# A change to a kernel

A Trainium2 kernel in raw Bass. Each change is traced through the code before it is run; then its result is given, and at the end why.

## The inputs

The reference program's inputs, by name, type and shape:

~~~text
L0_attn_u: float32 [2, 2048, 128]
L0_attn_in_proj_w: float32 [642, 128]
L0_attn_conv_w: float32 [384, 4]
L0_attn_conv_b: float32 [384]
L0_attn_conv_w_bw: float32 [384, 4]
L0_attn_conv_b_bw: float32 [384]
L0_attn_dt_bias: float32 [2]
L0_attn_dt_bias_bw: float32 [2]
L0_attn_A_log: float32 [2]
L0_attn_A_b_log: float32 [2]
L0_attn_D: float32 [2]
L0_attn_D_b: float32 [2]
L0_attn_norm_w: float32 [256]
L0_attn_out_proj_w: float32 [128, 256]
L0_ffn_gate_w: float32 [8, 128]
L0_ffn_gate_b: float32 [8]
L0_ffn_expert_bias: float32 [8]
L0_ffn_w1: float32 [8, 128, 512]
L0_ffn_b1: float32 [8, 512]
L0_ffn_w2: float32 [8, 512, 128]
L0_ffn_b2: float32 [8, 128]
L0_c: float32 [2, 128]
L0_wmod: float32 [128, 768]
~~~

## The kernel

This version passes the check below. Parts that the changes do not touch are left out, as marked.

~~~python
from contextlib import ExitStack
import numpy as np
import concourse.bass as bass
from concourse import mybir
F32 = mybir.dt.float32
BF16 = mybir.dt.bfloat16
ALU = mybir.AluOpType
ACT = mybir.ActivationFunctionType
AX_X = mybir.AxisListType.X
P = 128
B, L, DM = 2, 2048, 128
NH, HD, NS = 2, 128, 64
DI = NH * HD
KC = 4
HALO = KC - 1
NE, FF = 8, 512
EPS = 1e-5
TPB = L // P
BT = 4
BLK = BT * P
NBLK = TPB // BT
NG = 3
STEPS = 2 * NBLK
CHUNKS = STEPS * BT
# ... lines 25 to 28 left out
NTOK = B * L
REGION_BITS = 13
REGION = 1 << REGION_BITS
assert REGION >= NTOK + 2 * P
NSLOT = NTOK // P + NE - 1
ROW = 2 * DM + 4
# ... lines 35 to 37 left out
B2K = 96
NSTEP = B * STEPS
# ... lines 40 to 45 stand in the diff
    b, s = divmod(S, STEPS)
    return (b, 1, NBLK - 1 - s) if s < NBLK else (b, 0, s - NBLK)
# ... lines 48 to 65 left out
    return NBLK * b - 1 if s == 0 and b >= 1 else None
# ... lines 67 to 86 stand in the diff
        nxt = b + 1 if b + 1 < B else None
        for j in range(BT):
# ... lines 89 to 104 left out
            if A1 is not None and j == 3:
                yield ("z", A1, 1)
            if g1 is not None and j == 3:
                yield ("h2", g1)
# ... lines 109 to 120 stand in the diff
        yield key
USE = {}
for _key in side_order():
    USE[_key] = len(USE)
def build(nc, u, w_xbc, w_zdt, conv_w, conv_b, dt_bias, a_log, d_skip, norm_w, w_out, gate_w, gate_b,
          w1, w2, b2, c_t, wmod, out):
    ctx = ExitStack()
    with ctx:
        def sb(name, shape, dt=F32):
            return ctx.enter_context(nc.sbuf_tensor(name, shape, dt))
        def sem(name):
            return ctx.enter_context(nc.semaphore(name))
        bank = [ctx.enter_context(nc.psum_tensor(f"bank{i}", [P, 512], F32)) for i in range(8)]
        NQ = 2 * NH * TPB
        W = NH * TPB
# ... lines 136 to 141 left out
        dsk = sb("dsk", [P, 2 * NH])
        nw = sb("nw", [P, NH])
        won = sb("won", [P, B, NH, DM])
        gw = sb("gw", [P, NE])
        gbias = sb("gbias", [P, 2, NE])
        gb_sum = sb("gb_sum", [P, NE])
# ... lines 148 to 151 left out
        ident = sb("ident", [P, P])
# ... lines 153 to 156 left out
        ones = sb("ones", [P, P])
        skip = sb("skip", [P, 2 * NH, P])
        b2p = sb("b2p", [B2K, NE, DM], BF16)
        b2one = sb("b2one", [B2K, P], BF16)
        padrow = sb("padrow", [P, ROW])
        pcol = sb("pcol", [P, 1])
        mhalf = sb("mhalf", [P, 2 * TPB])
        pick = sb("pick", [3 * NH * TPB, TPB, P], BF16)
# ... lines 165 to 171 left out
        RAW = sb("raw", [P, NG * RAWW])
        raw = RAW[:, :].rearrange("p (g c) -> p g c", g=NG)
# ... lines 174 to 176 left out
        YZB = yzb[:, :, :].rearrange("p t c -> p (t c)")
        wm = YZB[:, 0:6 * DM]
        wo = YZB[:, 6 * DM:8 * DM].rearrange("p (h c) -> p h c", h=NH)
# ... lines 180 to 187 left out
        biasb = sb("biasb", [P, 2 * NH, TPB])
        ab = sb("ab", [P, 2 * NH, TPB])
        aneg = sb("aneg", [P, 2 * NH])
        sp = sb("sp", [P, 8, NQ])
        dtv = sb("dtv", [P, B, NQ])
        av = sb("av", [P, B, NQ])
        etab = sb("etab", [P, B, 2, NQ])
        wB = sb("wB", [P, B, NQ])
        etot = sb("etot", [P, B, 2, TPB])
# ... lines 197 to 203 stand in the diff
        bc = sb("bc", [P, 2, BLK])
# ... lines 205 to 219 left out
        rows = sb("rows", [P, RB * BT, ROW])
# ... lines 221 to 236 left out
        s_win = sem("s_win")
        s_small = sem("s_small")
        s_wf = sem("s_wf")
        s_b2in = sem("s_b2in")
# ... lines 241 to 246 stand in the diff
        s_modc = sem("s_modc")
        s_row = sem("s_row")
        s_scaled = sem("s_scaled")
# ... lines 250 to 254 left out
        s_free = [sem(f"s_free{k}") for k in range(2)]
# ... lines 256 to 258 left out
        s_rstd = sem("s_rstd")
        s_xn = sem("s_xn")
        s_zt = sem("s_zt")
        s_dve = sem("s_dve")
        s_spe = sem("s_spe")
        s_a = sem("s_a")
        s_wB = sem("s_wB")
        s_rep = sem("s_rep")
        s_split = sem("s_split")
        s_eparts = sem("s_eparts")
# ... lines 269 to 309 left out
        s_pad = sem("s_pad")
# ... lines 311 to 354 left out
        SPARE = NE * REGION - P
        SPARE = NE * REGION - P
        routed = nc.dram_tensor("routed_rows", (NE * REGION, ROW), F32, kind="Internal").ap()
        def hold(eng, signal, value):
            eng.wait_ge(signal, value)
        def hold_dma(eng, signal, value):
            eng.wait_ge(signal, value)
            eng.sem_inc(s_held, 1)
# ... lines 363 to 368 left out
        def side(u):
            return bank[6 + u % 2]
# ... lines 371 to 376 left out
        def wait_full(eng, u):
            eng.wait_ge(s_full[u % 2], u // 2 + 1)
        def wait_free(eng, u):
            eng.wait_ge(s_free[u % 2], u // 2 + 1)
        def take(eng, u):
            if u >= 2:
# ... lines 383 to 390 stand in the diff
            u_rows = u.rearrange("b (t p) d -> p (b t) d", p=P)
            h = TPB // 2
# ... lines 393 to 398 left out
            sp_.dma_start(wx[:, :], w_xbc).then_inc(s_win, 16)
# ... lines 400 to 443 left out
        def _(pool):
            n = [0]
            def link(ins):
                n[0] += 1
                ins.then_inc(s_const, 1)
                hold(pool, s_const, n[0])
            def const(ins):
                n[0] += 1
                ins.then_inc(s_const, 1)
# ... lines 453 to 459 stand in the diff
                pool.tensor_scalar(ve[:, :], mv[:, :, 1], EPS, 1.0, ALU.add, ALU.mult).then_inc(s_ve, 1)
                hold(pool, s_ve, A + 1)
                pool.tensor_tensor(rstd[:, :], ve[:, :], mhalf[:, 0:BT], ALU.pow).then_inc(s_rstd, 1)
            for d in range(2):
                sgn = 1 - 2 * d
                const(pool.affine_select(out=incl[:, d, :], in_=ones[:, :], compare_op=ALU.is_ge, fill=0.0, base=0,
                                         pattern=[[sgn, P]], channel_multiplier=-sgn))
                const(pool.affine_select(out=strict[:, d, :], in_=ones[:, :], compare_op=ALU.is_gt, fill=0.0, base=0,
                                         pattern=[[-sgn, P]], channel_multiplier=sgn))
            reciprocal_deviation(0)
            for d in range(2):
                sgn = 1 - 2 * d
                const(pool.affine_select(out=negm[:, d], in_=negm[:, d], compare_op=ALU.is_ge,
# ... lines 473 to 492 stand in the diff
                done = HALO * S + HALO - 1 - k
                if S > 0 or k < HALO - 1:
                    hold(pool, s_tapb, done)
# ... lines 496 to 500 left out
                pool.tensor_tensor(accb[:, :], accb[:, :], prod[:, :], ALU.add).then_inc(s_tapb, 1)
            def raw_bc_there(S):
                b, d, blk = step_of(S)
                hold(pool, s_scaled, 1)
                hold(pool, s_fill0, NFILL0 - 1)
                wait_free(pool, USE["raw", NBLK * b + NBLK - 1 - blk, 2])
            raw_bc_there(0)
# ... lines 508 to 513 stand in the diff
                            allow_small_or_imprecise_dtypes=True))
            const(pool.iota(pcol[:, :], pattern=[[0, 1]], base=0, channel_multiplier=1,
                            allow_small_or_imprecise_dtypes=True))
            const(pool.iota(region0[:, :], pattern=[[REGION, NE]], base=0, channel_multiplier=0,
                            allow_small_or_imprecise_dtypes=True))
# ... lines 519 to 530 stand in the diff
                    last = pool.tensor_scalar(lseg[:, Q % LA, h, :], strict[:, d, :],
                                              av[:, b, col(d, h, t)], 1.0, ALU.mult, ALU.mult)
                last.then_inc(s_L, 1)
            nrn = [0]
            def norms(b, d, t0, t1, squares):
                hold(pool, s_sq, squares)
                nrn[0] += 1
                pool.tensor_scalar(rt[:, t0:t1], ssq[:, b, d, t0:t1], 0.25 / DI, EPS, ALU.mult,
                                   ALU.add).then_inc(s_rt, 1)
# ... lines 540 to 604 left out
            for Q in range(NCH):
# ... lines 606 to 608 left out
                nxt = b + 1 if b + 1 < B else None
# ... lines 610 to 630 left out
                if j == 3 and g2 is not None:
# ... lines 632 to 637 stand in the diff
            scatter(LASTG - 2)
# ... lines 639 to 656 left out
            def put(s):
                hold(pool, s_ob, s + 1)
                hold(pool, s_tok, s + 1)
                pool.indirect_dma_start(out_rows, bass.IndirectOffsetOnAxis(ap=tok[:, s % 4, :].bitcast(mybir.dt.uint32), axis=0),
                                        ob[:, s % 4, :], None, bounds_check=NTOK - 1, oob_is_err=False).then_inc(s_out[s % 4], 16)
# ... lines 662 to 666 left out
            for k in range(4):
# ... lines 668 to 673 stand in the diff
                b, i = divmod(A, NBLK)
# ... lines 675 to 681 stand in the diff
            def keep_raw(A, g):
                b, i = divmod(A, NBLK)
                u = USE["raw", A, g]
                c0 = at_raw(b, NBLK - 1 - i)
                wait_full(act, u)
                act.activation(raw[:, g, c0:c0 + BLK], side(u)[:, :], ACT.Copy).then_inc(s_free[u % 2], 1)
            def tanh_z(A, m):
                u = USE["z", A, m]
                k = 2 * A + m
                wait_full(act, u)
# ... lines 692 to 710 stand in the diff
                if S >= 1:
                    act.wait_ge(s_bc, S)
                act.activation(accb[:, :], raw[:, NH, at_raw(b, k):at_raw(b, k) + BLK], ACT.Identity,
                               bias=cb[:, d, NH:NG], scale=cw[:, d, NH, KC - 1:KC]).then_inc(s_tap0b, 1)
            def tap0_x(S, g):
                b, d, k = step_of(S)
                X = NH * S + g
                wait_free(act, USE["raw", NBLK * b + NBLK - 1 - k, g])
# ... lines 719 to 727 left out
            def tanh_x(S, g):
                if S >= 2:
                    act.wait_ge(s_sg, BT * (S - 1))
                act.wait_ge(s_tap, HALO * (NH * S + g + 1))
                act.activation(cx[:, S % 2, g, :], bank[1][:, :], ACT.Tanh).then_inc(s_th, 1)
            def two_c(S):
# ... lines 734 to 736 left out
                act.activation(cc[0:NS, S % 2, :], bc[NS:2 * NS, S % 2, :], ACT.Copy)
                act.activation(cc[NS:2 * NS, S % 2, :], bc[NS:2 * NS, S % 2, :], ACT.Copy).then_inc(s_cc, 1)
# ... lines 739 to 746 stand in the diff
                for h in range(NH):
                    last = act.activation(bs[:, Q % TM, h, h, :], bank[0][:, DI:DI + NS], ACT.Copy,
                                          scale=wB[:, b, col(d, h, t)])
# ... lines 750 to 765 left out
            def forward(g):
                b, i = divmod(g, NBLK)
                act.wait_ge(s_rn, b * (NBLK + 1) + i + 2)
                for j in range(BT):
                    last = act.activation(yzf[:, g % 2, j, :], yzf[:, g % 2, j, :], ACT.Copy,
                                          scale=rn[:, b, 0, BT * i + j:BT * i + j + 1])
                last.then_inc(s_y1, 1)
            def out_T(g, m):
# ... lines 774 to 777 left out
                act.activation(yT[:, 2 * m:2 * m + 2, :], side(u)[:, :].rearrange("p (j c) -> p j c", j=2),
                               ACT.Copy).then_inc(s_free[u % 2], 1)
            def second_T(g):
# ... lines 781 to 784 left out
                act.activation(h2c[:, :, :], side(u)[:, :].rearrange("p (j c) -> p j c", j=BT),
                               ACT.Copy).then_inc(s_free[u % 2], 1)
            act.wait_ge(s_small, NSMALL)
# ... lines 788 to 822 stand in the diff
                    tanh_bc(1)
# ... lines 824 to 843 left out
            for Q in range(NCH):
# ... lines 845 to 866 left out
                if A1 is not None and j == 3:
                    tanh_z(A1, 1)
                if g1 is not None and j == 3:
                    second_T(g1)
# ... lines 871 to 882 stand in the diff
            out_T(LASTG, 1)
# ... lines 884 to 886 left out
            def rows_T(s):
# ... lines 888 to 890 left out
                act.activation(hTs[:, s % 2, :], bank[s % 2][:, 0:P], ACT.Copy).then_inc(s_eTc, 1)
# ... lines 892 to 908 left out
        def _(pe):
            def turn(A):
                u = USE["xT", A]
                take(pe, u)
                for j in range(BT):
# ... lines 914 to 946 stand in the diff
            def project(A, g):
                u = USE["raw", A, g]
                take(pe, u)
                wait_free(pe, USE["xT", A])
                pe.matmul(side(u)[:, :], wx[:, g * P:(g + 1) * P], hT[:, NBLK - 1 - A % NBLK, :],
                          start=True, stop=True).then_inc(s_full[u % 2], 1)
            def project_z(A, m):
                u = USE["z", A, m]
                take(pe, u)
                for j in range(2):
                    c0 = (2 * m + j) * P
                    last = pe.matmul(side(u)[:, j * DI:(j + 1) * DI], hT[:, NBLK - 1 - A % NBLK, c0:c0 + P], wz[:, 0:DI],
                                     start=True, stop=True)
                last.then_inc(s_full[u % 2], 1)
            def prepare(Q):
                b, d, t = chunk_of(Q)
                S, j = divmod(Q, BT)
                c0 = (t % BT) * P
                tx, sg = bank[0], bank[2 + Q % 2]
# ... lines 966 to 973 stand in the diff
                    pe.transpose(tx[:, h * HD:(h + 1) * HD], cx[:, S % 2, h, c0:c0 + P], ident[:, :])
                pe.transpose(tx[:, DI:DI + NS], bc[0:NS, S % 2, c0:c0 + P], ident[0:NS, 0:NS]).then_inc(s_tx, 1)
                if Q >= 2:
# ... lines 977 to 983 stand in the diff
                for h in range(NH):
                    last = pe.matmul(sg[:, h * P:(h + 1) * P], lseg[:, Q % LA, h, :], incl[:, d, :],
# ... lines 986 to 1063 left out
                last = pe.matmul(bank[0][:, m * B:(m + 1) * B], wm[:, m * DM:(m + 1) * DM], csil[:, :], start=True, stop=True)
# ... lines 1065 to 1091 stand in the diff
                A, A1, g, g1, g2 = proj_at(S), gate_at(S), out_at(S, 0), out_at(S, 1), out_at(S, 2)
                nxt = b + 1 if b + 1 < B else None
# ... lines 1094 to 1112 left out
                if A1 is not None and j == 3:
                    project_z(A1, 1)
                if g1 is not None and j == 3:
                    h2_turn(g1)
# ... lines 1117 to 1128 stand in the diff
            ranks(LASTG - 2)
# ... lines 1130 to 1184 left out
        def _(dve):
            def fill0(ins):
                ins.then_inc(s_fill0, 1)
# ... lines 1188 to 1196 stand in the diff
            fill0(dve.memset(biasb[:, :, :], 0.0))
# ... lines 1198 to 1202 left out
            def stats(A):
                b, i = divmod(A, NBLK)
                k = NBLK - 1 - i
                dve.wait_ge(s_x[2 * b + k // 2], 16)
                if A >= 1:
                    dve.wait_ge(s_xn, BT * A)
                for j in range(BT):
                    dve.bn_stats(stat[:, j, :], xs[:, b * TPB + k * BT + j, :]).then_inc(s_st, 1)
                if A >= 1:
                    dve.wait_ge(s_rstd, A)
                for j in range(BT):
                    dve.wait_ge(s_st, BT * A + j + 1)
                    last = dve.bn_aggr(mv[:, j, :], stat[:, j, :])
                last.then_inc(s_mv, 1)
            def normed(A):
                b, i = divmod(A, NBLK)
                k = NBLK - 1 - i
                dve.wait_ge(s_rstd, A + 1)
                dve.wait_ge(s_mv, A + 1)
                if A >= 1:
                    wait_free(dve, USE["xT", A - 1])
                for j in range(BT):
                    dve.tensor_scalar(xn[:, j, :], xs[:, b * TPB + k * BT + j, :], mv[:, j, 0:1], rstd[:, j:j + 1],
                                      ALU.subtract, ALU.mult).then_inc(s_xn, 1)
            def gate_z(A, m):
# ... lines 1228 to 1230 left out
                t0 = at_zs(b, (NBLK - 1 - i) * BT + 2 * m)
                dve.wait_ge(s_zt, k + 1)
                dve.scalar_tensor_tensor(out=zs[:, t0:t0 + 2, :].rearrange("p t c -> p (t c)"), in0=zt[:, :],
                                         scalar=1.0, in1=side(u)[:, :], op0=ALU.add,
                                         op1=ALU.mult).then_inc(s_free[u % 2], 1)
            NL = 6
            cnt = [0]
            def link(ins):
# ... lines 1239 to 1296 stand in the diff
                c0 = at_raw(b, blk) + (k - HALO) * (1 - 2 * d)
                if k == HALO - 1:
                    dve.wait_ge(s_tap0, X + 1)
                else:
                    dve.wait_ge(s_tap, HALO * X + HALO - 1 - k)
                dve.scalar_tensor_tensor(out=bank[1][:, :], in0=raw[:, g, c0:c0 + BLK],
                                         scalar=cw[:, d, g, k:k + 1], in1=bank[1][:, :],
                                         op0=ALU.mult, op1=ALU.add).then_inc(s_tap, 1)
            def taps_x(S, g):
                for k in (2, 1, 0):
                    tap_x(S, g, k)
            def gate_x(S, g):
                dve.wait_ge(s_th, NH * S + g + 1)
                dve.scalar_tensor_tensor(out=cx[:, S % 2, g, :], in0=cx[:, S % 2, g, :], scalar=1.0,
                                         in1=bank[1][:, :], op0=ALU.add, op1=ALU.mult).then_inc(s_gx, 1)
            def gate_bc(S):
                dve.wait_ge(s_thb, S + 1)
                dve.scalar_tensor_tensor(out=bc[:, S % 2, :], in0=bc[:, S % 2, :], scalar=1.0, in1=accb[:, :],
                                         op0=ALU.add, op1=ALU.mult).then_inc(s_bc, 1)
            def mix(Q):
                b, d, t = chunk_of(Q)
                sg = bank[2 + Q % 2]
                c0 = (t % BT) * P
# ... lines 1320 to 1327 stand in the diff
                    dve.scalar_tensor_tensor(out=ms[:, Q % 2, h, :], in0=es[:, Q % 2, h, :],
                                             scalar=dtv[:, b, col(d, h, t)], in1=sg[:, DI:DI + P],
                                             op0=ALU.mult, op1=ALU.mult)
                dve.tensor_tensor(cs[:, Q % 2, :], cc[:, (Q // BT) % 2, c0:c0 + P], sg[:, DI + P:DI + 2 * P],
                                  ALU.mult).then_inc(s_m, 1)
# ... lines 1333 to 1461 left out
            stats(0)
            dve.wait_ge(s_pmod, 1)
# ... lines 1464 to 1510 stand in the diff
                        tap_x(1, 0, 2)
# ... lines 1512 to 1538 left out
            for Q in range(NCH):
# ... lines 1540 to 1542 left out
                nxt = b + 1 if b + 1 < B else None
                if Q + 1 < NCH:
                    mix(Q + 1)
                conv_a(S, j)
# ... lines 1547 to 1552 stand in the diff
                    dve.wait_ge(s_b2, 10)
                    dve.wait_ge(s_gate, 1)
                    dve.memset(rows[:, :, 2 * DM:], 0.0).then_inc(s_tail, 1)
                if S == STEPS and j == 2:
                    p0 = at_raw(1, 0)
                    dve.memset(raw[:, :, p0 - HALO:p0], 0.0).then_inc(s_halo, 1)
# ... lines 1559 to 1570 left out
                if nxt is not None:
                    if (s, j) in STAT_AT:
# ... lines 1573 to 1588 stand in the diff
            place(LASTG - 2)
# ... lines 1590 to 1701 left out
~~~

## The check

Each version is built for the chip and then run in the instruction-level simulator with its race detector on. The run must end, and the outputs must be finite and agree with the reference within bounds. A version can fail by a data race, a semaphore race, a deadlock, NaN or inf, wrong values, a read of memory that it has not written, or a refusal by the build. The simulator fills memory that was never written with NaN and refuses most reads of bytes that still belong to an earlier tile.

## Change 1, to the kernel above

~~~diff
--- before.py
+++ after.py
@@ -40,6 +40,10 @@
 NCH = B * CHUNKS
 RB = 3
 LA = 3
+HALF = TPB // 2
+PIECES = ((0, HALF, TPB, ((1, HALF, TPB),)), (0, 0, HALF, ((0, 0, TPB), (1, 0, HALF))),
+          (1, 0, TPB, ((0, 0, TPB), (1, 0, TPB))))
+PIECE_AT = {0: 0, HALF: 1, CHUNKS: 2}
 TAILG = B * NBLK - 2
 POSR = 2 * NBLK - 2
 def step_of(S):
@@ -67,20 +71,18 @@
 TURN_AT = {(2, 3): 0, (3, 1): 1, (3, 3): 2, (4, 1): 3}
 NORM_AT = {(2, 2): 0, (3, 0): 1, (3, 2): 2, (4, 0): 3}
 STAT_AT = {(2, 1): 0, (2, 3): 1, (3, 1): 2, (3, 3): 3}
+def piece_of(Q):
+    return 0 if Q < HALF else 1 if Q < CHUNKS else 2
+def piece_steps():
+    return {("dt", 0, 0): 1, ("arg", 0, 0): 1, ("exp", 0, 1): 1, ("one", 0, 1): 1, ("log", 0, 2): 1, ("end", 0, 2): 1,
+            ("sums", 0, 3): 1, ("tables", 0, 3): 1, ("copies", 1, 0): 1, ("rows", 1, 1): 1, ("cut", 1, 1): 1,
+            ("dt", 4, 2): 2, ("arg", 4, 3): 2, ("exp", 5, 0): 2, ("one", 5, 1): 2, ("log", 5, 2): 2, ("end", 5, 3): 2,
+            ("sums", 6, 0): 2, ("tables", 6, 0): 2, ("copies", 6, 1): 2, ("rows", 6, 2): 2, ("cut", 6, 3): 2}
+PIECE = piece_steps()
 def side_order():
-    for A in (0, 1):
-        yield ("xT", A)
-    for g in (2, 0, 1):
-        yield ("raw", 0, g)
-    yield ("xT", 2)
-    for g in (2, 0, 1):
-        yield ("raw", 1, g)
-    yield ("xT", 3)
-    yield ("dt", 0)
-    for m in (0, 1):
-        yield ("z", 0, m)
-    yield ("pfx", 0)
-    yield ("erow", 0)
+    for key in (("xT", 0), ("raw", 0, 2), ("raw", 0, 0), ("xT", 1), ("raw", 0, 1), ("dt", 0), ("xT", 2),
+                ("raw", 1, 2), ("raw", 1, 0), ("raw", 1, 1), ("pfx", 0), ("xT", 3), ("erow", 0), ("z", 0, 0), ("z", 0, 1)):
+        yield key
     for S in range(NSTEP):
         A, A1, g, g1, g2 = proj_at(S), gate_at(S), out_at(S, 0), out_at(S, 1), out_at(S, 2)
         b, s = divmod(S, STEPS)
@@ -109,12 +111,9 @@
             if nxt is not None:
                 if (s, j) in TURN_AT:
                     yield ("xT", NBLK * nxt + TURN_AT[s, j])
-                if (s, j) == (4, 2):
-                    yield ("dt", nxt)
-                if (s, j) == (6, 0):
-                    yield ("pfx", nxt)
-                if (s, j) == (6, 2):
-                    yield ("erow", nxt)
+            for name, key in (("dt", "dt"), ("sums", "pfx"), ("rows", "erow")):
+                if (name, S, j) in PIECE:
+                    yield (key, PIECE[name, S, j])
     last = B * NBLK - 1
     for key in (("lg", last - 2), ("yT", last, 0), ("yT", last, 1), ("rk", last - 2), ("h2", last - 1), ("o", last),
                 ("lg", last - 1), ("rk", last - 1), ("h2", last), ("lg", last), ("rk", last)):
@@ -197,7 +196,8 @@
         e0rep = sb("e0rep", [P, 2, 3, W])
         er = sb("er", [3 * W, 2 * P])
         esplit = sb("esplit", [3 * W, 2, 2 * P], BF16)
-        eparts = sb("eparts", [3 * W, B, 2, P], BF16)
+        eparts = sb("eparts", [3 * W, len(PIECES), 2, P], BF16)
+        ident3 = sb("ident3", [3 * W, W])
         accb = sb("accb", [P, BLK])
         prod = sb("prod", [P, BLK])
         cx = sb("cx", [P, 2, NH, BLK])
@@ -241,6 +241,7 @@
         s_const = sem("s_const")
         s_fill0 = sem("s_fill0")
         s_csil = sem("s_csil")
+        s_pick = sem("s_pick")
         s_ab = sem("s_ab")
         s_csbc = sem("s_csbc")
         s_pmod = sem("s_pmod")
@@ -383,8 +384,8 @@
                 eng.wait_ge(s_free[u % 2], u // 2)
         out_rows = out.rearrange("b t d -> (b t) d")
         LASTG = B * NBLK - 1
-        NFILL0 = 7
-        NCONST = 18
+        NFILL0 = 6
+        NCONST = 17
         block = ctx.enter_context(nc.Block())
         @block.sync
         def _(sp_):
@@ -453,7 +454,9 @@
             link(pool.memset(ident[:, :], 0.0))
             link(pool.affine_select(out=ident[:, :], in_=ident[:, :], compare_op=ALU.not_equal, fill=1.0, base=0,
                                     pattern=[[-1, P]], channel_multiplier=1))
-            hold(pool, s_fill0, 4)
+            link(pool.tensor_tensor(ident3[:, :], ident[0:3 * W, 0:W], ident[0:3 * W, W:2 * W], ALU.add))
+            link(pool.tensor_tensor(ident3[:, :], ident3[:, :], ident[0:3 * W, 2 * W:3 * W], ALU.add))
+            hold(pool, s_fill0, 3)
             const(pool.tensor_copy(identb[:, :], ident[:, :]))
             def reciprocal_deviation(A):
                 hold(pool, s_mv, A + 1)
@@ -473,20 +476,11 @@
                                          fill=MASKED, base=0, pattern=[[0, NH], [sgn, P]], channel_multiplier=-sgn))
             reciprocal_deviation(1)
             hold(pool, s_small, NSMALL)
-            hold(pool, s_fill0, 6)
+            hold(pool, s_fill0, 5)
             for k in range(2 * NH):
                 last = pool.tensor_scalar(biasb[:, k, :], biasb[:, k, :], dtb[:, k:k + 1], 1.0, ALU.add, ALU.mult)
             link(last)
             reciprocal_deviation(2)
-            for c in range(3):
-                pv = pick[c * W:(c + 1) * W, :, :].rearrange("k t (h n) -> k t h n", h=NH)
-                for h in range(NH):
-                    last = pool.affine_select(out=pv[:, :, h, :], in_=pv[:, :, h, :], compare_op=ALU.not_equal, fill=1.0,
-                                              base=-h * TPB, pattern=[[-1, TPB], [0, NS]], channel_multiplier=1)
-                link(last)
-                if c == 0:
-                    reciprocal_deviation(3)
-                    hold(pool, s_rstd, NBLK)
             def taps_bc(S, k):
                 b, d, blk = step_of(S)
                 c0 = at_raw(b, blk) + (k - HALO) * (1 - 2 * d)
@@ -508,6 +502,8 @@
             taps_bc(0, 2)
             taps_bc(0, 1)
             taps_bc(0, 0)
+            reciprocal_deviation(3)
+            hold(pool, s_rstd, NBLK)
             const(pool.iota(rank8[:, :], pattern=[[-1, NE]], base=NE, channel_multiplier=0,
                             allow_small_or_imprecise_dtypes=True))
             const(pool.iota(ids[:, :], pattern=[[P, B * TPB]], base=0, channel_multiplier=1,
@@ -519,12 +515,10 @@
             link(pool.iota(nextrow[:, 0, :], pattern=[[REGION, NE]], base=0, channel_multiplier=0,
                            allow_small_or_imprecise_dtypes=True))
             assert n[0] == NCONST, n[0]
-            hold_dma(pool, s_fill0, NFILL0)
-            pool.dma_start(routed[SPARE:SPARE + P, :], padrow[:, :]).then_inc(s_pad, 16)
             def decay_rows(Q):
                 b, d, t = chunk_of(Q)
-                if Q % CHUNKS == 0:
-                    hold(pool, s_a, b + 1)
+                if Q in PIECE_AT:
+                    hold(pool, s_a, PIECE_AT[Q] + 1)
                 if Q >= LA:
                     hold(pool, s_sg, Q - LA + 1)
                 for h in range(NH):
@@ -632,6 +626,8 @@
                     scatter(g2)
                 if S == 3 and j == 2:
                     cut_b2()
+                    hold_dma(pool, s_fill0, NFILL0)
+                    pool.dma_start(routed[SPARE:SPARE + P, :], padrow[:, :]).then_inc(s_pad, 16)
             second_deviation(LASTG - 1)
             forward_norms(LASTG)
             numbers(LASTG - 1)
@@ -668,6 +664,10 @@
                 hold(pool, s_out[k], 16 * ((NSLOT - k + 3) // 4))
         @block.scalar
         def _(act):
+            act.wait_ge(s_const, 4)
+            act.activation(pick[:, :, :].rearrange("k t (h n) -> k t h n", h=NH),
+                           ident3[:, :].rearrange("k (h t) -> k t h", h=NH).unsqueeze(3).broadcast_to([3 * W, TPB, NH, NS]),
+                           ACT.Copy).then_inc(s_pick, 1)
             act.wait_ge(s_mod, 32)
             act.activation(csil[:, :], ct_in[:, :], ACT.Silu).then_inc(s_csil, 1)
             def modulate(A):
@@ -675,7 +675,7 @@
                 u = USE["xT", A]
                 wait_full(act, u)
                 if b >= 1 and i == 0:
-                    wait_full(act, USE["dt", b - 1])
+                    wait_full(act, USE["dt", 1])
                     wait_full(act, USE["z", NBLK * b - 1, 1])
                 act.activation(hT[:, NBLK - 1 - i, :], side(u)[:, :], ACT.Identity, bias=modc[:, 0, b:b + 1],
                                scale=modc[:, 1, b:b + 1]).then_inc(s_free[u % 2], 1)
@@ -692,19 +692,27 @@
                 if k >= 1:
                     wait_free(act, USE["z", (k - 1) // 2, (k - 1) % 2])
                 act.activation(zt[:, :], side(u)[:, :], ACT.Tanh, scale=0.5).then_inc(s_zt, 1)
-            def softplus_exp(b):
-                act.wait_ge(s_spe, b * 4 + 1)
-                act.activation(sp[:, 2, :], sp[:, 1, :], ACT.Exp, scale=-1.0).then_inc(s_spe, 1)
-            def softplus_log(b):
-                act.wait_ge(s_spe, b * 4 + 3)
-                act.activation(sp[:, 4, :], sp[:, 3, :], ACT.Ln).then_inc(s_spe, 1)
-            def decay_tables(b):
-                u = USE["pfx", b]
+            def tiles_of(v, p):
+                return v.rearrange("p (q t) -> p q t", t=TPB)[:, :, PIECES[p][1]:PIECES[p][2]]
+            def softplus_exp(p):
+                act.wait_ge(s_spe, p * 4 + 1)
+                act.activation(tiles_of(sp[:, 2, :], p), tiles_of(sp[:, 1, :], p), ACT.Exp,
+                               scale=-1.0).then_inc(s_spe, 1)
+            def softplus_log(p):
+                act.wait_ge(s_spe, p * 4 + 3)
+                act.activation(tiles_of(sp[:, 4, :], p), tiles_of(sp[:, 3, :], p), ACT.Ln).then_inc(s_spe, 1)
+            def decay_tables(p):
+                u = USE["pfx", p]
+                b = PIECES[p][0]
                 wait_full(act, u)
-                act.activation(etab[:, b, :, :], side(u)[:, 0:2 * NQ].rearrange("p (k c) -> p k c", k=2), ACT.Exp)
-                act.activation(etot[:, b, :, :],
-                               side(u)[:, 2 * NQ:2 * NQ + 2 * TPB].rearrange("p (d t) -> p d t", d=2),
-                               ACT.Exp).then_inc(s_free[u % 2], 1)
+                for d, t0, t1 in PIECES[p][3]:
+                    for k in range(2):
+                        c0 = k * NQ + d * W
+                        act.activation(etab[:, b, k, d * W:(d + 1) * W].rearrange("p (h t) -> p h t", h=NH)[:, :, t0:t1],
+                                       side(u)[:, c0:c0 + W].rearrange("p (h t) -> p h t", h=NH)[:, :, t0:t1], ACT.Exp)
+                    c0 = 2 * NQ + d * TPB
+                    last = act.activation(etot[:, b, d, t0:t1], side(u)[:, c0 + t0:c0 + t1], ACT.Exp)
+                last.then_inc(s_free[u % 2], 1)
             def tap0_bc(S):
                 b, d, k = step_of(S)
                 wait_free(act, USE["raw", NBLK * b + NBLK - 1 - k, 2])
@@ -739,8 +747,8 @@
             def tokens_major(Q):
                 b, d, t = chunk_of(Q)
                 act.wait_ge(s_tx, Q + 1)
-                if Q % CHUNKS == 0:
-                    act.wait_ge(s_wB, b + 1)
+                if Q in PIECE_AT:
+                    act.wait_ge(s_wB, PIECE_AT[Q] + 1)
                 if Q >= TM:
                     act.wait_ge(s_ys, Q - TM + 1)
                 act.activation(xt[:, Q % TM, :], bank[0][:, 0:DI], ACT.Copy)
@@ -788,35 +796,35 @@
             act.activation(ab[:, :, 0], alog[:, :], ACT.Exp).then_inc(s_ab, 1)
             act.wait_ge(s_modc, 1)
             modulate(0)
-            modulate(1)
             act.wait_ge(s_scaled, 1)
             keep_raw(0, 2)
             tap0_bc(0)
             keep_raw(0, 0)
+            modulate(1)
             tap0_x(0, 0)
             keep_raw(0, 1)
+            softplus_exp(0)
             modulate(2)
+            softplus_log(0)
             for g in (2, 0, 1):
                 keep_raw(1, g)
-            modulate(3)
+            tanh_x(0, 0)
             act.wait_ge(s_pmod, 2)
             for b in range(B):
                 last = act.activation(row[:, b, :, :], bank[2 + b][:, :].rearrange("p (k c) -> p k c", k=4), ACT.Copy)
             last.then_inc(s_row, 1)
-            tanh_z(0, 0)
-            tanh_z(0, 1)
-            tanh_x(0, 0)
-            softplus_exp(0)
-            softplus_log(0)
+            decay_tables(0)
             tap0_x(0, 1)
             tanh_bc(0)
             tanh_x(0, 1)
-            decay_tables(0)
             two_c(0)
+            modulate(3)
             tap0_bc(1)
             tap0_x(1, 0)
             tokens_major(0)
             decays(0)
+            tanh_z(0, 0)
+            tanh_z(0, 1)
             def conv_first(S, j):
                 if S == 0 and j == 1:
                     tanh_x(1, 0)
@@ -871,12 +879,12 @@
                 if nxt is not None:
                     if (s, j) in TURN_AT:
                         modulate(NBLK * nxt + TURN_AT[s, j])
-                    if (s, j) == (5, 0):
-                        softplus_exp(nxt)
-                    if (s, j) == (5, 2):
-                        softplus_log(nxt)
-                    if (s, j) == (6, 0):
-                        decay_tables(nxt)
+                if ("exp", S, j) in PIECE:
+                    softplus_exp(PIECE["exp", S, j])
+                if ("log", S, j) in PIECE:
+                    softplus_log(PIECE["log", S, j])
+                if ("tables", S, j) in PIECE:
+                    decay_tables(PIECE["tables", S, j])
             squares(NCH - 1)
             forward(LASTG)
             out_T(LASTG, 0)
@@ -914,33 +922,38 @@
                     pe.wait_ge(s_xn, BT * A + j + 1)
                     last = pe.transpose(side(u)[:, j * P:(j + 1) * P], xn[:, j, :], ident[:, :])
                 last.then_inc(s_full[u % 2], 1)
-            def step_sizes(b):
-                u = USE["dt", b]
+            def step_sizes(p):
+                u = USE["dt", p]
+                b, t0, t1 = PIECES[p][0:3]
                 take(pe, u)
                 for i in range(NBLK):
-                    wait_free(pe, USE["xT", NBLK * b + i])
-                for t in range(TPB):
+                    if t0 // BT <= NBLK - 1 - i < t1 // BT:
+                        wait_free(pe, USE["xT", NBLK * b + i])
+                for t in range(t0, t1):
                     last = pe.matmul(side(u)[:, NDT * t:NDT * (t + 1)], hT[:, t // BT, (t % BT) * P:(t % BT + 1) * P],
                                      wz[:, DI:ZW], start=True, stop=True)
                 last.then_inc(s_full[u % 2], 1)
-            def sums(b):
-                u = USE["pfx", b]
+            def sums(p):
+                u = USE["pfx", p]
+                b = PIECES[p][0]
                 take(pe, u)
-                pe.wait_ge(s_a, b + 1)
-                for d in range(2):
+                pe.wait_ge(s_a, p + 1)
+                for d, t0, t1 in PIECES[p][3]:
+                    part = av[:, b, d * W:(d + 1) * W].rearrange("p (h t) -> p h t", h=NH)[:, :, t0:t1]
                     for k, m in enumerate((incl[:, d, :], strict[:, d, :])):
-                        pe.matmul(side(u)[:, k * NQ + d * W:k * NQ + (d + 1) * W], m, av[:, b, d * W:(d + 1) * W],
+                        c0 = k * NQ + d * W
+                        pe.matmul(side(u)[:, c0:c0 + W].rearrange("p (h t) -> p h t", h=NH)[:, :, t0:t1], m, part,
                                   start=True, stop=True)
                     for h in range(NH):
-                        last = pe.matmul(side(u)[h * NS:(h + 1) * NS, 2 * NQ + d * TPB:2 * NQ + (d + 1) * TPB],
-                                         ones[:, 0:NS], av[:, b, d * W + h * TPB:d * W + (h + 1) * TPB],
-                                         start=True, stop=True)
+                        c0 = 2 * NQ + d * TPB
+                        last = pe.matmul(side(u)[h * NS:(h + 1) * NS, c0 + t0:c0 + t1], ones[:, 0:NS],
+                                         av[:, b, d * W + h * TPB + t0:d * W + h * TPB + t1], start=True, stop=True)
                 last.then_inc(s_full[u % 2], 1)
-            def start_rows(b):
-                u = USE["erow", b]
+            def start_rows(p):
+                u = USE["erow", p]
                 take(pe, u)
-                pe.wait_ge(s_rep, b + 1)
-                for d in range(2):
+                pe.wait_ge(s_rep, p + 1)
+                for d in sorted({d for d, t0, t1 in PIECES[p][3]}):
                     last = pe.transpose(side(u)[0:3 * W, d * P:(d + 1) * P], e0rep[:, d].rearrange("p c k -> p (c k)"),
                                         ident[:, :])
                 last.then_inc(s_full[u % 2], 1)
@@ -966,8 +979,8 @@
                 if j == 0:
                     pe.wait_ge(s_gx, NH * (S + 1))
                     pe.wait_ge(s_cc, S + 1)
-                if Q % CHUNKS == 0:
-                    pe.wait_ge(s_eparts, b + 1)
+                if Q in PIECE_AT:
+                    pe.wait_ge(s_eparts, PIECE_AT[Q] + 1)
                 if Q >= 1:
                     pe.wait_ge(s_xt, Q)
                 for h in range(NH):
@@ -977,7 +990,7 @@
                     pe.wait_ge(s_m, Q - 1)
                 pe.matmul(sg[:, DI:DI + P], bc[0:NS, S % 2, c0:c0 + P], cc[0:NS, S % 2, c0:c0 + P],
                           start=True, stop=True)
-                pe.matmul(sg[:, DI + P:DI + 2 * P], pick[:, t, :], eparts[:, b, d, :], start=True, stop=True)
+                pe.matmul(sg[:, DI + P:DI + 2 * P], pick[:, t, :], eparts[:, piece_of(Q), d, :], start=True, stop=True)
                 pe.matmul(sg[:, 0:DI], identb[:, :], negm[:, d, :, :].rearrange("p h i -> p (h i)"),
                           start=True, stop=False, skip_group_check=True)
                 pe.wait_ge(s_L, Q + 1)
@@ -1065,27 +1078,29 @@
             last.then_inc(s_pmod, 1)
             pe.wait_ge(s_const, 2)
             turn(0)
+            pe.wait_ge(s_win, 32)
+            project(0, 2)
+            project(0, 0)
+            turn(1)
+            project(0, 1)
+            step_sizes(0)
+            turn(2)
+            for g in (2, 0, 1):
+                project(1, g)
             for b in range(B):
                 last = pe.matmul(bank[2 + b][:, :], csil_bc[:, b, :], wm[:, 2 * DM:6 * DM], start=True, stop=True)
             last.then_inc(s_pmod, 1)
-            turn(1)
-            pe.wait_ge(s_win, 32)
-            for g in (2, 0, 1):
-                project(0, g)
-            turn(2)
-            for g in (2, 0, 1):
-                project(1, g)
-            turn(3)
-            step_sizes(0)
-            for m in range(2):
-                project_z(0, m)
             pe.wait_ge(s_const, NCONST - 5)
             sums(0)
+            turn(3)
             start_rows(0)
             pe.wait_ge(s_modc, 1)
             pe.wait_ge(s_row, 1)
-            pe.wait_ge(s_scaled, 1)
+            pe.wait_ge(s_scaled, 2)
+            pe.wait_ge(s_pick, 1)
             prepare(0)
+            for m in range(2):
+                project_z(0, m)
             for Q in range(NCH):
                 S, j = divmod(Q, BT)
                 b, s = divmod(S, STEPS)
@@ -1117,12 +1132,12 @@
                 if nxt is not None:
                     if (s, j) in TURN_AT:
                         turn(NBLK * nxt + TURN_AT[s, j])
-                    if (s, j) == (4, 2):
-                        step_sizes(nxt)
-                    if (s, j) == (6, 0):
-                        sums(nxt)
-                    if (s, j) == (6, 2):
-                        start_rows(nxt)
+                if ("dt", S, j) in PIECE:
+                    step_sizes(PIECE["dt", S, j])
+                if ("sums", S, j) in PIECE:
+                    sums(PIECE["sums", S, j])
+                if ("rows", S, j) in PIECE:
+                    start_rows(PIECE["rows", S, j])
             logits(LASTG - 2)
             y_turn(LASTG, 0)
             y_turn(LASTG, 1)
@@ -1188,9 +1203,8 @@
             fill0(dve.memset(ones[:, :], 1.0))
             fill0(dve.memset(mhalf[:, :], -0.5))
             fill0(dve.memset(negm[:, :, :, :], 0.0))
-            fill0(dve.memset(pick[:, :, :], 0.0))
             dve.wait_ge(s_csil, 1)
-            dve.wait_ge(s_fill0, 4)
+            dve.wait_ge(s_fill0, 3)
             for b in range(B):
                 last = dve.tensor_scalar(csil_bc[:, b, :], ones[:, :], csil[:, b:b + 1], None, ALU.mult)
             last.then_inc(s_csbc, 1)
@@ -1239,58 +1253,74 @@
                 cnt[0] += 1
                 ins.then_inc(s_dve, 1)
                 dve.wait_ge(s_dve, cnt[0])
-            def softplus_arg(b):
-                u = USE["dt", b]
+            def tiles_of(v, p):
+                return v.rearrange("p (q t) -> p q t", t=TPB)[:, :, PIECES[p][1]:PIECES[p][2]]
+            def spt(k, p):
+                return tiles_of(sp[:, k, :], p)
+            def softplus_arg(p):
+                u = USE["dt", p]
+                t0, t1 = PIECES[p][1:3]
                 wait_full(dve, u)
                 dt_cols = side(u)[:, 0:NDT * TPB].rearrange("p (t h) -> p h t", h=NH)
                 for d in range(2):
-                    last = dve.tensor_tensor(sp[:, 0, d * W:(d + 1) * W].rearrange("p (h t) -> p h t", h=NH),
-                                             dt_cols, biasb[:, d * NH:(d + 1) * NH, :], ALU.add)
+                    last = dve.tensor_tensor(sp[:, 0, d * W:(d + 1) * W].rearrange("p (h t) -> p h t", h=NH)[:, :, t0:t1],
+                                             dt_cols[:, :, t0:t1], biasb[:, d * NH:(d + 1) * NH, t0:t1], ALU.add)
                 last.then_inc(s_free[u % 2], 1)
                 wait_free(dve, u)
-                link(dve.tensor_scalar(sp[:, 5, :], sp[:, 0, :], -1.0, None, ALU.mult))
-                dve.tensor_tensor(sp[:, 1, :], sp[:, 0, :], sp[:, 5, :], ALU.max).then_inc(s_spe, 1)
-            def softplus_one(b):
-                dve.wait_ge(s_spe, b * 4 + 2)
-                dve.tensor_scalar(sp[:, 3, :], sp[:, 2, :], 1.0, None, ALU.add).then_inc(s_spe, 1)
-            def softplus_end(b):
-                dve.wait_ge(s_spe, b * 4 + 4)
-                link(dve.tensor_scalar(sp[:, 5, :], sp[:, 3, :], -1.0, None, ALU.add))
-                link(dve.tensor_scalar(sp[:, 6, :], sp[:, 5, :], 0.0, None, ALU.is_equal))
-                link(dve.tensor_tensor(sp[:, 5, :], sp[:, 5, :], sp[:, 6, :], ALU.add))
-                dve.reciprocal(sp[:, 7, :], sp[:, 5, :])
-                dve.tensor_tensor(sp[:, 4, :], sp[:, 4, :], sp[:, 2, :], ALU.mult)
-                link(dve.tensor_tensor(sp[:, 6, :], sp[:, 6, :], sp[:, 2, :], ALU.mult))
-                dve.tensor_tensor(sp[:, 4, :], sp[:, 4, :], sp[:, 7, :], ALU.mult)
-                link(dve.tensor_scalar(sp[:, 0, :], sp[:, 0, :], 0.0, None, ALU.max))
-                link(dve.tensor_tensor(sp[:, 4, :], sp[:, 4, :], sp[:, 6, :], ALU.add))
-                link(dve.tensor_tensor(dtv[:, b, :], sp[:, 4, :], sp[:, 0, :], ALU.add))
-                dve.tensor_tensor(av[:, b, :], dtv[:, b, :], ab[:, :, :].rearrange("p k t -> p (k t)"),
+                link(dve.tensor_scalar(spt(5, p), spt(0, p), -1.0, None, ALU.mult))
+                dve.tensor_tensor(spt(1, p), spt(0, p), spt(5, p), ALU.max).then_inc(s_spe, 1)
+            def softplus_one(p):
+                dve.wait_ge(s_spe, p * 4 + 2)
+                dve.tensor_scalar(spt(3, p), spt(2, p), 1.0, None, ALU.add).then_inc(s_spe, 1)
+            def softplus_end(p):
+                b, t0, t1 = PIECES[p][0:3]
+                dve.wait_ge(s_spe, p * 4 + 4)
+                link(dve.tensor_scalar(spt(5, p), spt(3, p), -1.0, None, ALU.add))
+                link(dve.tensor_scalar(spt(6, p), spt(5, p), 0.0, None, ALU.is_equal))
+                link(dve.tensor_tensor(spt(5, p), spt(5, p), spt(6, p), ALU.add))
+                dve.reciprocal(spt(7, p), spt(5, p))
+                dve.tensor_tensor(spt(4, p), spt(4, p), spt(2, p), ALU.mult)
+                link(dve.tensor_tensor(spt(6, p), spt(6, p), spt(2, p), ALU.mult))
+                dve.tensor_tensor(spt(4, p), spt(4, p), spt(7, p), ALU.mult)
+                link(dve.tensor_scalar(spt(0, p), spt(0, p), 0.0, None, ALU.max))
+                link(dve.tensor_tensor(spt(4, p), spt(4, p), spt(6, p), ALU.add))
+                link(dve.tensor_tensor(tiles_of(dtv[:, b, :], p), spt(4, p), spt(0, p), ALU.add))
+                dve.tensor_tensor(tiles_of(av[:, b, :], p), tiles_of(dtv[:, b, :], p), ab[:, :, t0:t1],
                                   ALU.mult).then_inc(s_a, 1)
-            def decay_copies(b):
-                wait_free(dve, USE["pfx", b])
-                for c in range(3):
-                    last = dve.tensor_copy(e0rep[:, :, c, :], etab[:, b, 0, :].rearrange("p (d k) -> p d k", d=2))
+            def decay_copies(p):
+                b = PIECES[p][0]
+                def part(v, d, t0, t1):
+                    return v[:, d * W:(d + 1) * W].rearrange("p (h t) -> p h t", h=NH)[:, :, t0:t1]
+                wait_free(dve, USE["pfx", p])
+                for d, t0, t1 in PIECES[p][3]:
+                    for c in range(3):
+                        last = dve.tensor_copy(e0rep[:, d, c, :].rearrange("p (h t) -> p h t", h=NH)[:, :, t0:t1],
+                                               part(etab[:, b, 0, :], d, t0, t1))
                 last.then_inc(s_rep, 1)
-                dve.tensor_tensor(wB[:, b, :], etab[:, b, 1, :], dtv[:, b, :], ALU.mult).then_inc(s_wB, 1)
+                for d, t0, t1 in PIECES[p][3]:
+                    last = dve.tensor_tensor(part(wB[:, b, :], d, t0, t1), part(etab[:, b, 1, :], d, t0, t1),
+                                             part(dtv[:, b, :], d, t0, t1), ALU.mult)
+                last.then_inc(s_wB, 1)
             nsp = [0]
             def split(ins):
                 nsp[0] += 1
                 ins.then_inc(s_split, 1)
                 dve.wait_ge(s_split, nsp[0])
-            def cut_starts(b):
-                u = USE["erow", b]
+            def cut_starts(p):
+                u = USE["erow", p]
+                c0 = min(d for d, t0, t1 in PIECES[p][3]) * P
+                cols = slice(c0, 2 * P)
                 wait_full(dve, u)
-                dve.tensor_copy(er[:, :], side(u)[0:3 * W, 0:2 * P]).then_inc(s_free[u % 2], 1)
+                dve.tensor_copy(er[:, cols], side(u)[0:3 * W, cols]).then_inc(s_free[u % 2], 1)
                 wait_free(dve, u)
-                split(dve.tensor_copy(esplit[:, 0, :], er[:, :]))
-                split(dve.tensor_tensor(er[:, :], er[:, :], esplit[:, 0, :], ALU.subtract))
-                split(dve.tensor_copy(esplit[:, 1, :], er[:, :]))
-                ep = eparts[:, b].rearrange("p d c -> p (d c)")
-                dve.tensor_copy(ep[0:W, :], esplit[0:W, 0, :])
-                dve.tensor_copy(ep[W:2 * W, :], esplit[W:2 * W, 1, :])
-                split(dve.tensor_tensor(er[:, :], er[:, :], esplit[:, 1, :], ALU.subtract))
-                dve.tensor_copy(ep[2 * W:3 * W, :], er[2 * W:3 * W, :]).then_inc(s_eparts, 1)
+                split(dve.tensor_copy(esplit[:, 0, cols], er[:, cols]))
+                split(dve.tensor_tensor(er[:, cols], er[:, cols], esplit[:, 0, cols], ALU.subtract))
+                split(dve.tensor_copy(esplit[:, 1, cols], er[:, cols]))
+                ep = eparts[:, p].rearrange("p d c -> p (d c)")
+                dve.tensor_copy(ep[0:W, cols], esplit[0:W, 0, cols])
+                dve.tensor_copy(ep[W:2 * W, cols], esplit[W:2 * W, 1, cols])
+                split(dve.tensor_tensor(er[:, cols], er[:, cols], esplit[:, 1, cols], ALU.subtract))
+                dve.tensor_copy(ep[2 * W:3 * W, cols], er[2 * W:3 * W, cols]).then_inc(s_eparts, 1)
             def tap_x(S, g, k):
                 b, d, blk = step_of(S)
                 X = NH * S + g
@@ -1320,8 +1350,8 @@
                 dve.wait_ge(s_e, Q + 1)
                 if Q >= 2:
                     dve.wait_ge(s_ys, Q - 1)
-                if Q % CHUNKS == 0:
-                    dve.wait_ge(s_a, b + 1)
+                if Q in PIECE_AT:
+                    dve.wait_ge(s_a, PIECE_AT[Q] + 1)
                 if Q % BT == 0:
                     dve.wait_ge(s_cc, Q // BT + 1)
                 for h in range(NH):
@@ -1464,47 +1494,50 @@
             dve.tensor_copy(modc[:, 0, :], bank[0][:, 0:B])
             dve.tensor_scalar(modc[:, 1, :], bank[0][:, B:2 * B], 1.0, None, ALU.add).then_inc(s_modc, 1)
             normed(0)
-            stats(1)
-            normed(1)
             dve.wait_ge(s_small, NSMALL)
             dve.tensor_scalar(cb[:, :, :], cb[:, :, :], 0.5, None, ALU.mult)
             dve.tensor_scalar(cw[:, :, :, :], cw[:, :, :, :], 0.5, None, ALU.mult).then_inc(s_scaled, 1)
+            stats(1)
+            normed(1)
             stats(2)
-            normed(2)
             dve.memset(bs[:, :, :, :, :], 0.0)
             dve.memset(st[:, 0, :], 0.0)
-            stats(3)
-            normed(3)
+            dve.memset(e0rep[:, :, :, :], 0.0)
             dve.wait_ge(s_ab, 1)
             link(dve.tensor_scalar(aneg[:, :], ab[:, :, 0], -1.0, None, ALU.mult))
             for k in range(2 * NH):
                 last = dve.tensor_scalar(ab[:, k, :], ones[:, 0:TPB], aneg[:, k:k + 1], None, ALU.mult)
             link(last)
+            normed(2)
             dve.wait_ge(s_const, NCONST - 5)
-            taps_x(0, 0)
             softplus_arg(0)
+            tap_x(0, 0, 2)
+            softplus_one(0)
+            tap_x(0, 0, 1)
+            tap_x(0, 0, 0)
+            softplus_end(0)
+            stats(3)
+            gate_x(0, 0)
+            decay_copies(0)
+            taps_x(0, 1)
+            cut_starts(0)
+            gate_bc(0)
+            gate_x(0, 1)
+            normed(3)
+            for k in range(2 * NH):
+                last = dve.tensor_scalar(skip[:, k, :], ident[:, :], dsk[:, k:k + 1], None, ALU.mult)
+            last.then_inc(s_scaled, 1)
+            mix(0)
             gate_z(0, 0)
             gate_z(0, 1)
-            gate_x(0, 0)
-            softplus_one(0)
-            softplus_end(0)
-            taps_x(0, 1)
-            gate_bc(0)
-            gate_x(0, 1)
-            decay_copies(0)
-            dve.tensor_tensor(gb_sum[:, :], gbias[:, 0, :], gbias[:, 1, :], ALU.add)
-            for k in range(2 * NH):
-                dve.tensor_scalar(skip[:, k, :], ident[:, :], dsk[:, k:k + 1], None, ALU.mult)
-            dve.memset(padrow[:, :], 0.0).then_inc(s_dve, 1)
-            cnt[0] += 1
-            dve.wait_ge(s_dve, cnt[0])
-            fill0(dve.memset(padrow[:, 2 * DM:2 * DM + 1], float(NTOK)))
-            cut_starts(0)
-            for h in range(NH):
-                for b in range(B):
-                    last = dve.tensor_scalar(won[:, b, h, :], wo[:, h, :], nw[:, h:h + 1], 0.5, ALU.mult, ALU.mult)
-            last.then_inc(s_scaled, 1)
-            mix(0)
+            def late_constants():
+                dve.tensor_tensor(gb_sum[:, :], gbias[:, 0, :], gbias[:, 1, :], ALU.add)
+                link(dve.memset(padrow[:, :], 0.0))
+                fill0(dve.memset(padrow[:, 2 * DM:2 * DM + 1], float(NTOK)))
+                for h in range(NH):
+                    for b in range(B):
+                        last = dve.tensor_scalar(won[:, b, h, :], wo[:, h, :], nw[:, h:h + 1], 0.5, ALU.mult, ALU.mult)
+                link(last)
             def conv_a(S, j):
                 if S == 0:
                     if j == 0:
@@ -1547,6 +1580,8 @@
                 carry(Q)
                 gate_y(Q)
                 conv_b(S, j)
+                if S == 1 and j == 2:
+                    late_constants()
                 if S == 1 and j == 3:
                     gates_of_rows()
                 if S == 4 and j == 3:
@@ -1573,16 +1608,10 @@
                         stats(NBLK * nxt + STAT_AT[s, j])
                     if (s, j) in NORM_AT:
                         normed(NBLK * nxt + NORM_AT[s, j])
-                    if (s, j) == (4, 3):
-                        softplus_arg(nxt)
-                    if (s, j) == (5, 1):
-                        softplus_one(nxt)
-                    if (s, j) == (5, 3):
-                        softplus_end(nxt)
-                    if (s, j) == (6, 1):
-                        decay_copies(nxt)
-                    if (s, j) == (6, 3):
-                        cut_starts(nxt)
+                for name, run in (("arg", softplus_arg), ("one", softplus_one), ("end", softplus_end),
+                                  ("copies", decay_copies), ("cut", cut_starts)):
+                    if (name, S, j) in PIECE:
+                        run(PIECE[name, S, j])
             choose(LASTG - 2)
             both(LASTG)
             second_norm(LASTG - 1)
~~~

### Trace

1. The hunks, in order.
- Constants: `HALF = 8`, `PIECES`, `PIECE_AT = {0: 0, 8: 1, 32: 2}`.
- `PIECE` schedules the later pieces. `side_order` gets a new opening order and piece 1's keys, so most `USE` numbers in the banks 6/7 rotation change.
- `eparts` grows to 3 pieces; new tile `ident3` [96, 32]; new semaphore `s_pick`.
- `NFILL0` 7 to 6, `NCONST` 18 to 17.
- Pool: `ident3` is built, the `pick` loop goes, `reciprocal_deviation(3)` moves behind the taps, the `padrow` DMA moves to S = 3.
- Act: writes `pick`; softplus, tables and the prologue are reordered by piece.
- PE: `step_sizes`, `sums`, `start_rows` per piece; prologue reordered, `s_scaled` 2 and `s_pick` waited on.
- DVE: `pick` memset gone, softplus, copies and cuts per piece, prologue reordered, `late_constants` at S = 1, j = 2.

2. Do the constants count out? Pool links: ident 1 and 2, `ident3` 3 and 4, `identb` 5, incl/strict 6 to 9, negm 10 and 11, biasb 12, five iotas 13 to 17. That is `NCONST` 17, and `NCONST - 5` = 12 still means "through biasb". Act's `act.wait_ge(s_const, 4)` covers both `ident3` sums, since each `link` waits before the next instruction is issued. With the `pick` memset gone, `ones`, `mhalf`, `negm` are fills 1 to 3, matching `hold(pool, s_fill0, 3)`. One fill lies in lines left out; the thresholds 5 and `NFILL0 - 1` = 5 agree with one removal each.

3. Is `pick` the same? `ident3[k, w]` is 1 where k mod 32 = w. The activation copies `ident3[k, h*16+t]` to `pick[k, t, h, n]`; both sides are [96, 16, 2, 64], partitions in dim 0, the broadcast a step of 0 in the free dims. The removed affine_select put 1 at k − 32c = 16h + t, the same pattern. PE waits on `s_pick` before `prepare(0)`. Closed.

4. Do the `USE` numbers match PE's order? New numbers: xT0 0, raw(0,2) 1, raw(0,0) 2, xT1 3, raw(0,1) 4, dt0 5, xT2 6, raw(1,·) 7 to 9, pfx0 10, xT3 11, erow0 12, z 13 and 14. PE issues `turn(0)`, `project(0, 2)`, `project(0, 0)`, `turn(1)`, `project(0, 1)`, `step_sizes(0)`, `turn(2)`, three `project(1, g)`, `sums(0)`, `turn(3)`, `start_rows(0)`, then after `prepare(0)` the two z. The orders are equal, so the take/full/free counts per parity line up.

5. Next, the four queues in the prologue, since DVE, PE, Act and Pool are all reshuffled. Early DVE: `normed(0)` needs `s_rstd` 1; `stats(1)`, `normed(1)` need Pool's second deviation and xT0 freed by `modulate(0)`. `stats(2)` follows; `normed(2)` needs `s_rstd` 3 (Pool after biasb, which needs only the small inputs and fills) and xT1 freed by `modulate(1)`. Act reaches `modulate(1)` after `keep_raw(0, 2)`, `tap0_bc(0)`, `keep_raw(0, 0)`, all fed by PE uses 1 and 2. No loop so far.

6. Softplus of piece 0: `step_sizes(0)` has t0 = 8, t1 = 16, so `t0 // BT <= NBLK - 1 - i < t1 // BT` picks i = 0 and 1, the two blocks already turned. `softplus_arg(0)` gives `s_spe` 1, Act's exp 2 (after `keep_raw(0, 1)`), `softplus_one` 3, the log 4 after `modulate(2)`, and `modulate(2)` depends on `normed(2)`, issued earlier on DVE. `softplus_end(0)` then raises `s_a` to 1. Closed.

7. After that DVE runs `stats(3)`: `s_xn` must be 12, which `normed(0..2)` gave. `gate_x(0, 0)` needs `s_th` 1; Act's `tanh_x(0, 0)` comes after `keep_raw(1, g)`, uses 7 to 9, freed in order (5 by `softplus_arg`, 6 by `modulate(2)`, 7 by `keep_raw`). `decay_copies(0)` needs use 10 freed: PE does `sums(0)` after the pmod matmuls with `s_a` 1, Act does the row copies and `decay_tables(0)`. DVE gets through, and `s_rep` becomes 1.

8. Then `taps_x(0, 1)`: Act's `tap0_x(0, 1)` stands right after `decay_tables(0)`, and any wait for bank 1 is met by `gate_x(0, 0)`. DVE comes to `cut_starts(0)`, which begins `wait_full(dve, u)` with u = `USE["erow", 0]` = 12, that is `s_full[0] >= 7`. Even uses 0, 2, 4, 6, 8, 10 give only 6; the seventh is the `last.then_inc(s_full[u % 2], 1)` of `start_rows(0)`.

9. Where is PE at that time? Its queue after `sums(0)` is `turn(3)`, then `start_rows(0)`. `turn(3)` contains `pe.wait_ge(s_xn, BT * A + j + 1)`, for A = 3, j = 0: `s_xn >= 13`. The only printed increments of `s_xn` are in `normed`, four per call, so after `normed(2)` the value is 12. The thirteenth comes from `normed(3)`.

10. Where is `normed(3)` on DVE? The new order is `decay_copies(0)`, `taps_x(0, 1)`, `cut_starts(0)`, `gate_bc(0)`, `gate_x(0, 1)`, `normed(3)`. It stands behind `cut_starts(0)`. So DVE waits for PE's `start_rows(0)`, and PE waits in `turn(3)` for DVE's `normed(3)`. Could either pass the other? The Trainium skill's PSUM page says the VectorE queue is strict FIFO, and its TensorE page allows only LDWEIGHTS to be pulled ahead, with matmuls in program order; a wait on `s_full` holds all DVE work behind it. Pool's `reciprocal_deviation(3)` does supply `s_rstd` 4 independently, but that does not issue `normed(3)`. In the removed lines, DVE's `normed(3)` was ahead of everything in softplus, so that wait was met early.

11. The remaining places, briefly. Act would stop too: `modulate(3)` waits for use 11, after `tanh_bc(0)` and `two_c(0)`, the latter needing `gate_bc(0)`. Piece 1's table ranges (d = 0 tiles 0 to 15, d = 1 tiles 0 to 7) are disjoint from piece 0's (d = 1 tiles 8 to 15). `e0rep` is memset before its partial copies, so the transpose reads no unwritten bytes. `won` now comes at Q = 6, ended by a `link`; later `s_m` increments on DVE follow it, and PE waits on those in `prepare`. Where `yzb` tiles land is in lines left out; `wo` covers columns 768 to 1023. None of these is reached before the stop.

12. Weighing: no printed operand is plainly illegal for the build, and no unordered access was found on the way. The cycle of steps 8 to 10 stands on every schedule: `cut_starts(0)` before `normed(3)` on DVE against `turn(3)` before `start_rows(0)` on PE. The forecast is a deadlock in the prologue, before the first chunk.

Verdict before the run: it deadlocks (chance of passing: 3 in 100).

### Result

The version deadlocked.

~~~text
DeadlockException: Deadlock detected!
simulate(): machine quiescent with 26 timeline(s) still parked — deadlock:
  core 0 I-1230: parked on SemWait { wait: SyncWait { sync_type: semaphore, id: 146, ant_name: Some("s_tap0b"), wait_mode: sem_ge_imm, wait_value: Some(2), wait_reg: None }, receive_overhead_ns: 8 }
  core 0 I-2368: parked on SemWait { wait: SyncWait { sync_type: semaphore, id: 150, ant_name: Some("s_bc"), wait_mode: sem_ge_imm, wait_value: Some(1), wait_reg: None }, receive_overhead_ns: 8 }
  core 0 I-3968: parked on SemWait { wait: SyncWait { sync_type: semaphore, id: 131, ant_name: Some("s_xn"), wait_mode: sem_ge_imm, wait_value: Some(13), wait_reg: None }, receive_overhead_ns: 29 }
  core 0 I-71: parked on SemWait { wait: SyncWait { sync_type: semaphore, id: 143, ant_name: Some("s_tap"), wait_mode: sem_ge_imm, wait_value: Some(96), wait_reg: None }, receive_overhead_ns: 0 }
[cut]
~~~

## Trying a fix

Steps 8 to 10 found it: `s_xn` 13 is PE's wait in `turn(3)`. `s_bc` 1 fits step 11's stopped Act; DVE's wait is not shown in the cut message. `normed(3)` must precede `cut_starts(0)`; moving it keeps PE's order and `side_order` intact.

~~~diff
--- before.py
+++ after.py
@@ -1521,8 +1521,8 @@
             decay_copies(0)
             taps_x(0, 1)
+            normed(3)
             cut_starts(0)
             gate_bc(0)
             gate_x(0, 1)
-            normed(3)
             for k in range(2 * NH):
                 last = dve.tensor_scalar(skip[:, k, :], ident[:, :], dsk[:, k:k + 1], None, ALU.mult)
~~~

At its new place `normed(3)` needs `s_rstd` 4, which Pool gives after `stats(3)` and its own taps, and use 6, freed by `modulate(2)`. Neither needs `cut_starts(0)`. PE then passes `turn(3)` and `start_rows(0)`, so use 12 fills. No count or space total changes. The main risk is a second fault behind the stop: `won` written at Q = 6 with its source inside `yzb`, or the per-piece tables, rest partly on left-out lines. Chance of passing: 80 in 100.

The patched version passed the check.

The pass confirms that the cycle was the only fault this check shows; the patched version was not run on a chip. The move cures it and keeps the change. `cut_starts(0)` and both gates behind it now also wait for `s_rstd` 4. The try's "`normed(3)` must precede `cut_starts(0)`" is too strong: by the code, `start_rows(0)` ahead of `turn(3)`, with their keys swapped in `side_order`, also breaks the cycle.

## Why change 1 failed

The deciding rule comes from the code's order of waits together with the Trainium skill's PSUM page: VectorE's queue is strict FIFO, and matmuls start and complete in program order. The kernel before the change also ran `turn(3)` before `start_rows(0)`, but there `normed(3)` preceded `softplus_arg(0)`, so nothing closed the loop. A chip would hang too, because no timing can meet the wait (not run).

The trace in hindsight. The forecast of a deadlock was right, and steps 8 to 10 decided it. The message confirms the wait in step 9, though it does not show the semaphore's value.

The word "still" in step 2 is off: before the change `NCONST - 5` was 13 and came after the three `pick` links, not right after biasb. In step 11, the stop of the scalar engine behind `two_c(0)` agrees with its parked entry, though that function's own wait is likely what is shown, since it is in lines left out. Step 2's remaining fill and step 11's placement of the `yzb` tiles also rested on left-out lines.

Step 11's "None of these is reached before the stop" is too broad: the `e0rep` memset and the copies of `decay_copies(0)` stand ahead of `cut_starts(0)` on DVE's queue, so the failing run reached them. Its checks of piece 1's ranges and of `won` do concern work behind the stop. The patched version keeps those lines and the `e0rep` memset, and passes. No second fault showed.

To carry over. When a prologue is reordered on several in-order queues, take each wait and check that its producer does not sit, on its own queue, behind a wait that needs work queued after the first one; matching bank-use order alone does not show this.
